# A change to a kernel

A Trainium2 kernel in raw Bass. Each change is traced through the code before it is run; then its result is given, and at the end why.

## The inputs

From the reference program:

~~~python
kernel_name = 'mk_gnn_resnorm_d4_gnn_r8_1d0580'
~~~

The reference program's inputs, by name, type and shape:

~~~text
x: float32 [6250, 64]
src: int32 [206250]
dst: int32 [206250]
edge_attr_16: float32 [206250, 16]
edge_attr_32: float32 [206250, 32]
L0_gnn_W1: float32 [160, 64]
L0_gnn_b1: float32 [64]
L0_gnn_W2: float32 [64, 64]
L0_gnn_b2: float32 [64]
L1_gnn_W_l: float32 [64, 64]
L1_gnn_b_l: float32 [64]
L1_gnn_W_r: float32 [64, 64]
L1_gnn_b_r: float32 [64]
L1_gnn_W_e: float32 [16, 64]
L1_gnn_att: float32 [4, 16]
L1_gnn_bias: float32 [64]
L1_gnn_gamma: float32 [64]
L1_gnn_beta: float32 [64]
L2_gnn_W: float32 [64, 64]
L2_gnn_a: float32 [128]
~~~

## The kernel

This version passes the check below. Parts that the changes do not touch are left out, as marked.

~~~python
import numpy as np
import concourse.bass as bass
from concourse import mybir
from contextlib import ExitStack
F32 = mybir.dt.float32
BF16 = mybir.dt.bfloat16
I32 = mybir.dt.int32
ALU = mybir.AluOpType
ACT = mybir.ActivationFunctionType
AX = mybir.AxisListType.X
P = 128
N = 6250
E = 206250
D = 64
HEADS = 4
B = 7
Q = 4
# ... lines 18 to 26 left out
KN = -(-N // P)
KP = KN + 1
NP = KP * P
NREST = N - (KN - 1) * P
HI = -(-(N + 1) // P)
# ... lines 32 to 44 left out
SG = 4
SB = -(-(ETILES + N - 1) // P)
NS = SB * P
# ... lines 48 to 53 left out
HALF_W = HI * P
BUILD = {"mlp": (48, 200, 4, 0), "gatv2": (8, 200, 2, 608)}
BUILT = [BUILD[a][3] + (BUILD[a][1] - BUILD[a][0]) * BUILD[a][2] for a in ("mlp", "gatv2")]
assert BUILT[0] == BUILD["gatv2"][3] and BUILT[1] * OCTET == NS
# ... lines 58 to 60 left out
assert PORTIONS[-1][0] + PORTIONS[-1][1] == SB
LOAD_AT, HOT_AT, GROUPS_AT, KEYS_AT = (tuple(a + 8 * h for h in range(5)) for a in (8, 10, 11, 15))
# ... lines 63 to 68 stand in the diff
        self.name, self.gathered, self.window, self.attr, self.heads = name, gathered, window, attr, heads
        self.gather_table, self.window_table = gather_table, window_table
        self.msg = D + heads
        self.row = D + 2 * heads
        self.parts = 3 if window == D else 1
        self.win_dt = BF16 if self.parts == 3 else F32
def in_slot(slot):
    return 16 * sum(min(B, ETILES - n * B) for n in range(slot, NB, GQ))
class Batch:
    def __init__(self, loop, c):
        self.loop, self.c = loop, c
        self.q = c % Q
        self.n = loop * U + c
        self.turn = loop * (U // Q) + c // Q
        self.gq = c % GQ
        self.gturn = loop * (U // GQ) + c // GQ
        self.four, self.fours = c // FOUR % 2, loop * (U // FOUR) + c // FOUR
        self.eights = loop * (U // (2 * FOUR)) + c // (2 * FOUR)
# ... lines 87 to 90 left out
    def used(self, back=0):
# ... lines 92 to 96 left out
    def tiles(self):
# ... lines 98 to 102 left out
def wait(eng, sem, count):
    if not isinstance(count, int) or count > 0:
        eng.wait_ge(sem, count)
# ... lines 106 to 110 left out
def load_windows(nc, eng, L, S, win, win_in, b, tiles):
# ... lines 112 to 114 left out
    for j, base in zip(tiles, bases):
        eng.dma_start(win[:, b.q, j, :], L.window_table[bass.ds(base, P), :]).then_inc(win_in[b.q], 16)
# ... lines 117 to 129 left out
def edge_pass(nc, L, S, hist):
# ... lines 131 to 135 left out
    ctx = ExitStack()
    with ctx:
        def sb(name, shape, dt=F32):
            return ctx.enter_context(nc.sbuf_tensor(f"{L.name}_{name}", shape, dt))
        def pb(name, shape):
            return ctx.enter_context(nc.psum_tensor(f"{L.name}_{name}", shape, F32))
        def sem(name):
            return ctx.enter_context(nc.semaphore(f"{L.name}_{name}"))
# ... lines 144 to 176 left out
        if hist:
            count_ps = pb("count_ps", [P, 512])
# ... lines 179 to 181 left out
            step_in = sb("step_in", [SB, P])
            step_run = sb("step_run", [SB, P])
# ... lines 184 to 189 stand in the diff
            tile_of = S["work"][:, :, :].rearrange("p k f -> p (k f)")[:, 0:PORTION * P].rearrange("p (b e) -> p b e", e=P)
            scratch = S["masks"][:, :, :, :].rearrange("p r a e -> p (r a e)").bitcast(BF16)
# ... lines 192 to 196 left out
        banks = [build_ps, count_ps] if hist else [build_ps]
        build_of = [bank[:, 0:OCTET * HI].rearrange("p (h e) -> p h e", e=OCTET) for bank in banks]
# ... lines 199 to 232 left out
        stored = [sem(f"stored{q}") for q in range(Q)]
# ... lines 234 to 258 left out
        tails_in, turned, turns_copied, scanned = sem("tails_in"), sem("turned"), sem("turns_copied"), sem("scanned")
        back, back_copied, chain_t = sem("back"), sem("back_copied"), sem("chain_t")
# ... lines 261 to 265 left out
        if hist:
# ... lines 267 to 270 left out
            step_turned, step_found, step_stored = sem("step_turned"), sem("step_found"), sem("step_stored")
# ... lines 272 to 278 stand in the diff
            return per_batch > 0 and (not isinstance(b.n, int) or build_from <= b.n < build_end)
# ... lines 280 to 295 left out
        def _(sp):
# ... lines 297 to 302 left out
            def step(i):
# ... lines 304 to 316 left out
                if o.exists():
                    wait(sp, sums_copied, o.used())
                    sp.dma_start(Tv[bass.ds(o.n, 1), :, :].rearrange("a p w -> p (a w)"),
                                 out_rows[:, o.q, :]).then_inc(stored[o.q], 16)
# ... lines 321 to 350 left out
            def load_tails():
                end = PASS_TAILS[-1][0] + PASS_TAILS[-1][1]
                for n in range(end - Q, end):
                    sp.wait_ge(stored[n % Q], Batch(0, n).landed())
# ... lines 355 to 359 left out
            def load_steps(n):
                for h, (k, m) in enumerate(PORTIONS):
                    if n == LOAD_AT[h]:
# ... lines 363 to 366 left out
                        sp.dma_start(tile_of[:, 0:m, :].rearrange("p b e -> p (b e)"),
                                     S["step_of"][k * P:(k + m) * P].unsqueeze(0).to_broadcast([P, m * P])
                                     ).then_inc(tiles_in, 16)
# ... lines 370 to 392 left out
            for n in range(NB - Q, NB):
                sp.wait_ge(stored[n % Q], Batch(0, n).landed())
# ... lines 395 to 400 left out
        def _(pool):
# ... lines 402 to 411 left out
            for r in range(RA):
                pool.wait_ge(back_copied, max(g + 1 for g, some in enumerate(backs) if any(row == r for _, row in some)))
# ... lines 414 to 418 left out
        def _(dve):
# ... lines 420 to 437 left out
            def add_gathered(b):
# ... lines 439 to 445 left out
                made = z[b.q % 2][:, 0:B * w]
# ... lines 447 to 488 left out
            def count_nodes(n):
# ... lines 490 to 492 left out
                if 0 <= g < len(COUNT_GROUPS):
                    wait(dve, nodes_counted, g - 1)
                    k, m = COUNT_GROUPS[g]
                    for e in range(m):
                        nc.vector.tensor_scalar(node_lo[:, g % 2, e, :], S["iota"][:, :], step_lo[:, k + e:k + e + 1], None,
                                                ALU.is_equal)
                        last = nc.vector.tensor_scalar(node_hi[:, g % 2, e, :], S["iota"][:, 0:HI], step_hi[:, k + e:k + e + 1],
                                                       step_edges[:, k + e:k + e + 1], ALU.is_equal, ALU.mult)
# ... lines 501 to 507 stand in the diff
                p, d = i + (-1), i + (-2)
# ... lines 509 to 534 left out
            def carry_tails(n):
# ... lines 536 to 541 left out
                if not soft and n == scan_at:
                    dve.wait_ge(turns_copied, len(turns))
                    v.memset(state[:, 0:1], 0.0)
                    v.tensor_tensor_scan(state[:, 1:TA + 1], through[0:M, 0:TA], tail_sums, 0.0, ALU.mult, ALU.add
                                         ).then_inc(scanned, 1)
# ... lines 547 to 557 left out
                if soft and n == scan_at + 2:
# ... lines 559 to 563 left out
                    v.tensor_tensor_scan(state[:, 1:TA + 1], gate, tail_sums, 0.0, ALU.mult, ALU.add
                                         ).then_inc(scanned, 1)
# ... lines 566 to 576 left out
            def step_work(n):
# ... lines 578 to 596 left out
                for h, (k, m) in enumerate(PORTIONS):
                    if n == HOT_AT[h]:
                        dve.wait_ge(tiles_in, 16 * (h + 1))
# ... lines 600 to 628 left out
        def _(act):
            def copy_sums(b):
                wait(act, sums_made, b.used())
                wait(act, stored[b.q], b.landed_before())
# ... lines 633 to 663 left out
            def copy_tails(n):
                if 0 <= n - turns_at < len(turns):
                    to, _, t0, k, j0, m = turns[n - turns_at]
                    act.wait_ge(turned, n - turns_at + 1)
# ... lines 668 to 676 left out
                if 0 <= n - backs_at < len(backs):
                    some = backs[n - backs_at]
                    act.wait_ge(back, n - backs_at + 1)
# ... lines 680 to 687 left out
                    last.then_inc(back_copied, 1)
            def copy_cols(n):
                for h, q, g in step_groups(n):
                    act.wait_ge(groups_made, q + 1)
                    for to, a in ((S["src_lo"][:, q * P:(q + 1) * P], 0), (S["keys"][:, q * P:(q + 1) * P], 1),
# ... lines 693 to 695 left out
                        act.activation(to, group_cols(q)[:, a * P:(a + 1) * P], ACT.Copy).then_inc(cols_copied, 1)
# ... lines 697 to 724 left out
        def _(pe):
            ident = S["ident"]
# ... lines 727 to 754 left out
            def turn_logits(b):
# ... lines 756 to 758 left out
                pe.transpose(lt_in[(b.q + 1) % 2], logits[:, b.q, :], ident[:, :]).then_inc(logits_turned, 1)
# ... lines 760 to 786 left out
            def count_nodes(n):
                g = n - COUNT_AT - 1
                if 0 <= g < len(COUNT_GROUPS):
# ... lines 790 to 792 left out
                    m = COUNT_GROUPS[g][1]
                    for e in range(m):
                        last = pe.matmul(count_ps[0:HI, 0:P], node_hi[:, g % 2, e, :], node_lo[:, g % 2, e, :],
# ... lines 796 to 801 stand in the diff
                wait(pe, hots_made, octet(b, k + 1))
# ... lines 803 to 858 left out
            def turn_tails(n):
                if 0 <= n - turns_at < len(turns):
# ... lines 861 to 870 left out
                    last.then_inc(turned, 1)
                if 0 <= n - backs_at < len(backs):
                    pe.wait_ge(scanned, 1)
                    pe.wait_ge(turns_copied, len(turns))
                    wait(pe, back_copied, n - backs_at)
                    for j, (a, r) in enumerate(backs[n - backs_at]):
                        last = pe.transpose(build_ps[:, j * M:(j + 1) * M], a[:, r * P:(r + 1) * P], ident[0:M, 0:M])
                    last.then_inc(back, 1)
# ... lines 879 to 887 left out
class Chain:
    def __init__(self, eng, sem):
        self.eng, self.sem, self.count = eng, sem, 0
    def __call__(self, instruction):
        instruction.then_inc(self.sem, 1)
        self.count += 1
        self.eng.wait_ge(self.sem, self.count)
def prepare(nc, L, S, A):
    ctx = ExitStack()
    with ctx:
        def sb(name, shape, dt=F32):
            return ctx.enter_context(nc.sbuf_tensor("prep_" + name, shape, dt))
        def sem(name):
            return ctx.enter_context(nc.semaphore("prep_" + name))
# ... lines 902 to 920 left out
        turned = [ctx.enter_context(nc.psum_tensor(f"prep_turned{n}", [P, SG * P], F32)) for n in range(2)]
# ... lines 922 to 940 left out
        scores_ps = ctx.enter_context(nc.psum_tensor("prep_scores", [P, 512], F32))
        w3T = sb("w3T", [D, D])
        w3_turned, w3_copied, scores_made = sem("w3_turned"), sem("w3_copied"), sem("scores_made")
# ... lines 944 to 950 stand in the diff
            (S["w2"][:, :], A["L0_gnn_W2"]),
            (S["b2"][:, :], A["L0_gnn_b2"].unsqueeze(0).to_broadcast([P, D])),
            (S["wlr"][:, 0:D], A["L1_gnn_W_l"]),
            (S["wlr"][:, D:2 * D], A["L1_gnn_W_r"]),
            (S["bias1"][:, 0:D], A["L1_gnn_b_l"].unsqueeze(0).to_broadcast([P, D])),
            (S["bias1"][:, D:2 * D], A["L1_gnn_b_r"].unsqueeze(0).to_broadcast([P, D])),
            (S["att_bc"][:, :], A["L1_gnn_att"].rearrange("h c -> (h c)").unsqueeze(0).to_broadcast([P, D])),
            (S["bias"][:, :], A["L1_gnn_bias"].unsqueeze(0).to_broadcast([P, D])),
            (S["gamma"][:, :], A["L1_gnn_gamma"].unsqueeze(0).to_broadcast([P, D])),
            (S["beta"][:, :], A["L1_gnn_beta"].unsqueeze(0).to_broadcast([P, D])),
# ... lines 961 to 965 left out
        def _(sp):
# ... lines 967 to 989 left out
            sp.dma_start(S["first_dram"][NTP:NTP + 1].unsqueeze(0), one_int[0:1, 0:1]).then_inc(bounds_out, 16)
            sp.dma_start(S["last_dram"][0:1].unsqueeze(0), one_int[0:1, 1:2]).then_inc(bounds_out, 16)
# ... lines 992 to 1009 left out
            sp.dma_start(S["base_row"][0:1, :], S["first_dram"][0:NTP].unsqueeze(0)).then_inc(back_in, 16)
# ... lines 1011 to 1051 left out
                    in_=tile_f[:, r:r + 1], in_offset=None).then_inc(S["steps_spread"], 16)
        @block.vector
        def _(dve):
# ... lines 1055 to 1080 left out
            for n, r in enumerate(jobs):
                m = min(SG, RB - r)
                dve.wait_ge(turned_made, n + 1)
                v.tensor_copy(S["src_cols"][:, r * P:(r + m) * P], turned[n % 2][:, 0:m * P]).then_inc(src_copied, 1)
# ... lines 1085 to 1123 left out
        def _(act):
# ... lines 1125 to 1133 left out
            act.activation(f["src"][:, :, :], rows["src"][:, :, :], ACT.Copy).then_inc(src_made, 1)
            act.wait_ge(rel_ready, 1)
            act.activation(rel_bf[:, :, :], f["rel"][:, :, :], ACT.Copy).then_inc(rel_made, 1)
# ... lines 1137 to 1142 left out
        def _(pe):
# ... lines 1144 to 1150 left out
            pe.transpose(scores_ps[0:RB, P:2 * P], f["dst"][:, :, P - 1], S["ident"][:, :]).then_inc(borders_turned, 1)
# ... lines 1152 to 1154 left out
            for n, r in enumerate(jobs):
                m = min(SG, RB - r)
                wait(pe, src_copied, n - 1)
                for j in range(m):
                    last = pe.transpose(turned[n % 2][:, j * P:(j + 1) * P], f["src"][:, r + j, :], S["ident"][:, :])
# ... lines 1160 to 1163 left out
            pe.transpose(scores_ps[0:D, 0:D], S["w3"][:, 0:D], S["ident"][0:D, 0:D]).then_inc(w3_turned, 1)
            pe.wait_ge(w3_copied, 1)
            pe.matmul(scores_ps[0:D, P:P + 2], w3T[:, :], S["a2"][:, :], start=True, stop=True
                      ).then_inc(scores_made, 1)
# ... lines 1168 to 1174 stand in the diff
            return ctx.enter_context(nc.semaphore("rank_" + name))
        self.nc, self.S = nc, S
# ... lines 1177 to 1192 stand in the diff
        chain(v.tensor_tensor(self.first[:, :], self.last[:, :], S["degree"][:, :], ALU.subtract))
        chain(v.tensor_scalar(self.first[:, :], self.first[:, :], 1.0, None, ALU.add))
        for e, t in ((self.first, self.tile_f), (self.last, self.tile_l)):
# ... lines 1196 to 1201 stand in the diff
                                     op0=ALU.mult, op1=ALU.add))
# ... lines 1203 to 1213 stand in the diff
class Projection:
    def __init__(self, nc, ctx, name, S, jobs):
        self.nc, self.S, self.jobs = nc, S, jobs
        self.turned = [ctx.enter_context(nc.psum_tensor(f"{name}_turned{n}", [D, SG * P], F32)) for n in range(2)]
        self.out = [ctx.enter_context(nc.psum_tensor(f"{name}_out{n}", [P, 512], F32)) for n in range(2)]
        self.lhsT = ctx.enter_context(nc.sbuf_tensor(name + "_lhsT", [D, 2, SG * P], F32))
        self.turned_made = ctx.enter_context(nc.semaphore(name + "_turned_made"))
        self.turned_copied = ctx.enter_context(nc.semaphore(name + "_turned_copied"))
        self.product_made = ctx.enter_context(nc.semaphore(name + "_product_made"))
        self.product_used = ctx.enter_context(nc.semaphore(name + "_product_used"))
    def on_tensor(self, pe, numbers):
        for n in numbers:
            _, k, m, source, _, _ = self.jobs[n]
            wait(pe, self.turned_copied, n - 1)
            for j in range(m):
                last = pe.transpose(self.turned[n % 2][:, j * P:(j + 1) * P], source[:, k + j, :],
                                    self.S["ident"][:, :])
            last.then_inc(self.turned_made, 1)
        for n in numbers:
            _, k, m, _, weights, cols = self.jobs[n]
            pe.wait_ge(self.turned_copied, n + 1)
            wait(pe, self.product_used, n - 1)
            for j in range(m):
                last = pe.matmul(self.out[n % 2][:, j * cols:(j + 1) * cols], self.lhsT[:, n % 2, j * P:(j + 1) * P],
                                 weights, start=True, stop=True)
            last.then_inc(self.product_made, 1)
# ... lines 1240 to 1246 left out
    def on_vector(self, dve, numbers, evacuate):
        for n in numbers:
            _, k, m, _, _, cols = self.jobs[n]
            dve.wait_ge(self.product_made, n + 1)
            evacuate(k, m, self.out[n % 2][:, 0:m * cols].rearrange("p (k w) -> p k w", k=m)
                     ).then_inc(self.product_used, 1)
    def numbers(self, kind, chunk):
        return [n for n, j in enumerate(self.jobs) if j[0] == (kind, chunk)]
CHUNK = 2 * SG
CHUNKS = [(k, min(CHUNK, KP - k)) for k in range(0, KP, CHUNK)]
NCH = len(CHUNKS)
# ... lines 1258 to 1262 left out
class Tables:
    def __init__(self, nc, ctx, L, S, projection):
        self.nc, self.L, self.S, self.projection = nc, L, S, projection
        n = L.name
        self.table = ctx.enter_context(nc.sbuf_tensor(n + "_table", [P, 2, CHUNK, L.cols], F32))
        self.filled = ctx.enter_context(nc.semaphore(n + "_filled"))
        self.stored = [ctx.enter_context(nc.semaphore(f"{n}_table_out{q}")) for q in range(2)]
        self.stores = 2
        if L.parts == 3:
            self.parts = ctx.enter_context(nc.sbuf_tensor(n + "_parts", [P, 2, CHUNK, 3 * L.window], BF16))
            self.rounded = ctx.enter_context(nc.semaphore(n + "_rounded"))
            self.left = ctx.enter_context(nc.semaphore(n + "_left"))
    def on_vector(self, dve, c):
        v, L, q = self.nc.vector, self.L, c % 2
        k0, m0 = CHUNKS[c]
        def evacuate(k, m, product):
            out = self.table[:, q, k - k0:k - k0 + m, :]
            if L.bias is None:
                return v.tensor_copy(out, product)
            return v.tensor_tensor(out, product, bc(L.bias, 1, [P, m, L.cols]), ALU.add)
        wait(dve, self.stored[q], 16 * self.stores * (c // 2))
        self.projection.on_vector(dve, self.projection.numbers("table", c), evacuate)
        dve.wait_ge(self.projection.product_used, self.projection.numbers("table", c)[-1] + 1)
        dve.sem_inc(self.filled, 1)
        if L.parts == 3:
            g, w = L.gathered, L.window
            left = self.table[:, q, 0:m0, g:g + w]
            for part in range(2):
                out = left if part == 0 else self.parts[:, q, 0:m0, 2 * w:3 * w]
                dve.wait_ge(self.rounded, 2 * c + part + 1)
                v.tensor_tensor(out, left, self.parts[:, q, 0:m0, part * w:(part + 1) * w], ALU.subtract
                                ).then_inc(self.left, 1)
    def on_scalar(self, act, c):
        L, q = self.L, c % 2
# ... lines 1297 to 1299 left out
        act.wait_ge(self.filled, c + 1)
        wait(act, self.stored[q], 16 * self.stores * (c // 2))
        for part in range(2):
            if part:
                act.wait_ge(self.left, 2 * c + 1)
            act.activation(self.parts[:, q, 0:m0, part * w:(part + 1) * w], self.table[:, q, 0:m0, g:g + w],
                           ACT.Copy).then_inc(self.rounded, 1)
    def store(self, eng, c):
        L, q = self.L, c % 2
        k0, m0 = CHUNKS[c]
        g, w = L.gathered, L.window
        eng.wait_ge(self.filled, c + 1)
        eng.dma_start(node_view(L.gather_table)[:, k0:k0 + m0, :], self.table[:, q, 0:m0, 0:g]
                     ).then_inc(self.stored[q], 16)
        if L.parts == 3:
            eng.wait_ge(self.left, 2 * (c + 1))
            eng.dma_start(node_view(L.window_table)[:, k0:k0 + m0, :], self.parts[:, q, 0:m0, :]
                         ).then_inc(self.stored[q], 16)
        else:
            with self.nc.allow_non_contiguous_dma(reason="a column of the window table"):
                eng.dma_start(node_view(L.window_table)[:, k0:k0 + m0, :], self.table[:, q, 0:m0, g:g + w]
                             ).then_inc(self.stored[q], 16)
    def all_stored(self, sp):
        for q in range(2):
            sp.wait_ge(self.stored[q], 16 * self.stores * len(range(q, NCH, 2)))
class Kept:
    def __init__(self, nc, ctx, L, S, projection):
# ... lines 1327 to 1332 stand in the diff
        self.projection.on_vector(dve, numbers, lambda k, m, product: self.nc.vector.tensor_copy(H[:, k:k + m, D:D + 2], product))
        dve.wait_ge(self.projection.product_used, numbers[-1] + 1)
        dve.sem_inc(self.filled, 1)
    def on_scalar(self, act, c):
# ... lines 1337 to 1356 stand in the diff
    T, C = S["T_" + L.name], S["C_" + L.name]
    ctx = ExitStack()
    with ctx:
        def sb(name, shape, dt=F32):
            return ctx.enter_context(nc.sbuf_tensor(f"{L.name}_d_{name}", shape, dt))
        def sem(name):
            return ctx.enter_context(nc.semaphore(f"{L.name}_d_{name}"))
# ... lines 1364 to 1383 left out
            shifted, weighed = sem("shifted"), sem("weighed")
# ... lines 1385 to 1391 stand in the diff
        done = L.index + 1
        centred, squared, squares_summed, root_done = sem("centred"), sem("squared"), sem("squares_summed"), sem("root")
# ... lines 1394 to 1400 stand in the diff
            scale = sb("scale", [P, D])
            bn_ps = [ctx.enter_context(nc.psum_tensor(f"gatv2_bn_ps{n}", [P, CHUNK * D], F32)) for n in range(2)]
            rows_ready, sum_made, bn_centred, bn_squared = (sem("rows_ready"), sem("sum_made"), sem("bn_centred"),
# ... lines 1404 to 1409 stand in the diff
        if nxt.window:
            jobs = []
            for c in range(NCH + 1):
                if L.name == "mlp" and c < NCH:
                    k0, m0 = CHUNKS[c][0], min(CHUNKS[c][1], K - CHUNKS[c][0])
                    jobs += [(("w2", c), k, min(SG, k0 + m0 - k), nodes, S["w2"][:, :], D)
                             for k in range(k0, k0 + m0, SG)]
                if L.name != "mlp" and c < NCH:
                    jobs += table_jobs(nxt, S, c)
                if L.name == "mlp" and c > 0:
                    jobs += table_jobs(nxt, S, c - 1)
            projection = Projection(nc, ctx, L.name + "_d", S, jobs)
            made = (Kept if L.name == "gatv2" else Tables)(nc, ctx, nxt, S, projection)
        else:
            made = projection = None
            x_stored, steps_in = sem("x_stored"), sem("steps_in")
        block = ctx.enter_context(nc.Block())
# ... lines 1427 to 1435 left out
        def _(sp):
# ... lines 1437 to 1439 left out
            for c in range(NCH):
                sp.dma_start(into[:, span(c), :], node_view(C)[:, span(c), :]).then_inc(carry_in[c], 16)
            if not nxt.window:
                sp.wait_ge(back_copied, len(backs))
                for row, s, n in step_parts(S):
                    sp.dma_start(row, S["step_of"][s:s + n].unsqueeze(0).to_broadcast([P, n])).then_inc(steps_in, 16)
                tiles, last = S["tiles_by_half"], SB - 1
                sp.dma_start(tiles[:, 0:P], S["step_of"].rearrange("(c s) -> c s", s=P)).then_inc(steps_in, 16)
                sp.dma_start(tiles[0:last, P:2 * P], S["step_of"][1:1 + last * P].rearrange("(c s) -> c s", s=P)
                             ).then_inc(steps_in, 16)
                sp.dma_start(tiles[last:last + 1, P:2 * P - 1], S["step_of"][NS - P + 1:NS].unsqueeze(0)
# ... lines 1451 to 1456 stand in the diff
                else:
                    k, m = CHUNKS[c]
                    sp.wait_ge(x_ready, c + 1)
                    sp.dma_start(node_view(nxt.gather_table)[:, k:k + m, :], X[:, k:k + m, :]).then_inc(x_stored, 16)
            if made:
                made.all_stored(sp)
            else:
                sp.wait_ge(x_stored, 16 * NCH)
# ... lines 1465 to 1472 stand in the diff
                        out=node_sums[:, k * L.row:(k + 1) * L.row], out_offset=None, in_=T,
# ... lines 1474 to 1477 left out
            pool.wait_ge(back_copied, len(backs))
# ... lines 1479 to 1484 left out
            for c in range(NCH):
# ... lines 1486 to 1493 stand in the diff
                    pe.wait_ge(wide_made, 1)
                wait(pe, copied, n - 1)
                for j in range(m):
                    last = pe.transpose(ps[n % 2][0:M, j * k:(j + 1) * k], src[0:k, c, j0 + j, 0:M],
                                        S["ident"][0:k, 0:k])
                last.then_inc(turned, 1)
            pe.wait_ge(scanned, 1)
            pe.wait_ge(copied, len(turns))
            for n, (src, m) in enumerate(backs):
# ... lines 1503 to 1505 left out
                last.then_inc(back, 1)
# ... lines 1507 to 1517 left out
            if made:
                for c in range(NCH + 1):
                    if L.name == "mlp" and c < NCH:
                        pe.wait_ge(summed, c + 1)
                        projection.on_tensor(pe, projection.numbers("w2", c))
                    t = c - 1
# ... lines 1524 to 1529 stand in the diff
                act.wait_ge(turned, n + 1)
                act.activation(
                    dst[:, t0:t0 + k * B].rearrange("f (n b) -> f b n", b=B)[:, j0:j0 + m, :],
                    ps[n % 2][0:M, 0:m * k].rearrange("f (b n) -> f b n", b=m), ACT.Copy
                ).then_inc(copied, 1)
# ... lines 1535 to 1538 left out
            for n, (src, m) in enumerate(backs):
                act.wait_ge(back, n + 1)
                part, to = (slice(0, M), slice(0, M)) if src is state else (slice(D, M), slice(M, L.row))
                act.activation(rows[:, 0:m, to], ps[n % 2][:, 0:m * P].rearrange("p (r f) -> p r f", r=m)[:, :, part],
                               ACT.Copy).then_inc(back_copied, 1)
# ... lines 1544 to 1558 left out
            for c in range(NCH + 2):
# ... lines 1560 to 1571 left out
                if c < NCH and L.name == "mlp":
                    projection.on_scalar(act, projection.numbers("w2", c))
                if made and c - 2 >= 0:
                    made.on_scalar(act, c - 2)
                if made and 0 <= c - 1 < NCH:
                    projection.on_scalar(act, projection.numbers("table", c - 1))
# ... lines 1578 to 1589 stand in the diff
                v.memset(top[:, NT:NTP], 0.0)
                v.memset(state[:, NT:NTP], 0.0)
                chain(v.tensor_scalar(gate[:, :], through, 1.0, BIG, ALU.subtract, ALU.mult))
                dve.wait_ge(copied, len(turns))
# ... lines 1594 to 1601 left out
                v.tensor_tensor_scan(state[:, TA + 1:NT], gate[:, 0:TR - 1], tail_sums[:, 0:TR - 1],
                                     state[:, TA:TA + 1], ALU.mult, ALU.add).then_inc(scanned, 1)
# ... lines 1604 to 1659 left out
            def combine(c):
# ... lines 1661 to 1667 left out
                if L.name == "mlp":
                    v.tensor_tensor(nodes[:, s, :], sums[:, s, :], into[:, s, :], ALU.add).then_inc(summed, 1)
# ... lines 1670 to 1679 left out
            def add_projected(c):
                s = span(c)
                m, own = s.stop - s.start, into[:, s, :]
                dve.wait_ge(summed, c + 1)
# ... lines 1684 to 1709 left out
            else:
                chain(v.memset(state[:, NT:NTP], 0.0))
                dve.wait_ge(copied, len(turns))
                v.tensor_tensor_scan(state[:, TA + 1:NT], through[:, 0:TR - 1], tail_sums[:, 0:TR - 1],
                                     state[:, TA:TA + 1], ALU.mult, ALU.add).then_inc(scanned, 1)
# ... lines 1715 to 1733 left out
SPAN_HALVES, UNITS, LAG, RING = 4, 7, 9, 12
# ... lines 1735 to 1745 left out
class Unit:
    def __init__(self, m, u):
        self.number, self.h = m * UNITS + u, m % CHUNKS_EACH * UNITS + u
        self.on_vector = u in DVE_UNITS
        before = m * len(DVE_UNITS) + sum(w < u for w in DVE_UNITS)
        self.of_its_kind = before if self.on_vector else self.number - before
# ... lines 1752 to 1755 left out
def soft_layer(nc, L, S, nxt):
    J, CE, SW = len(SOFT_SPANS), CHUNKS_EACH, SPAN_HALVES * P
    ctx = ExitStack()
    with ctx:
        def sb(name, shape, dt=F32):
            return ctx.enter_context(nc.sbuf_tensor(f"gsoft_{name}", shape, dt))
        def pb(name):
            return ctx.enter_context(nc.psum_tensor(f"gsoft_{name}", [P, 512], F32))
        def sem(name):
            return ctx.enter_context(nc.semaphore(f"gsoft_{name}"))
# ... lines 1766 to 1779 left out
        tiles, before, gates = S["tiles_by_half"], sb("before", [SB, P]), sb("gates_made", [SB, P])
# ... lines 1781 to 1783 left out
        scores = sb("scores", [P, SB])
        squares, norm, back, scale = sb("squares", [D, 1]), sb("norm", [P, 1]), sb("back", [P, 1]), sb("scale", [P, 1])
# ... lines 1786 to 1796 left out
        tiles_in, gates_made, gates_stored = sem("tiles_in"), sem("gates_made"), sem("gates_stored")
# ... lines 1798 to 1816 left out
        block = ctx.enter_context(nc.Block())
# ... lines 1818 to 1829 left out
        def span(c):
            k, m = CHUNKS[c]
# ... lines 1832 to 1834 left out
        TIMES = (J - 1) * CE + LAG + CE + 3 + STORE_AT[-1][0]
# ... lines 1836 to 1846 stand in the diff
            sp.dma_start(before[0:1, 0:1], S["step_of"][0:1].unsqueeze(0)).then_inc(tiles_in, 16)
            blocks = S["blocks"].rearrange("p (s h e) -> p s h e", s=SB, e=P)
            def load(n):
                j, c = n // CE, n % CE
                h, q = SOFT_SPANS[j]
                on_pool, on_vector = units_before(UNITS * max(0, n - RING + 1))
                wait(sp, heavy_made, on_pool)
                wait(sp, finished, on_vector)
# ... lines 1855 to 1871 left out
            for c in range(NCH):
                sp.dma_start(into[:, span(c), :], node_view(S["merged"])[:, span(c), :]).then_inc(into_in[c], 16)
            for row, s, n in step_parts(S):
                sp.dma_start(row, S["step_of"][s:s + n].unsqueeze(0).to_broadcast([P, n])).then_inc(steps_in, 16)
            for c in range(NCH):
                k, m = CHUNKS[c]
                sp.wait_ge(x_ready[c % 2], c // 2 + 1)
                sp.dma_start(node_view(nxt.gather_table)[:, k:k + m, :], X[:, k:k + m, :]).then_inc(x_stored, 16)
# ... lines 1880 to 1882 left out
        def _(pool):
# ... lines 1884 to 1902 left out
            def store(j, c):
                h = SOFT_SPANS[j][0] + c
                pool.wait_ge(rows_copied, j + 1)
                pool.indirect_dma_start(
                    out=S["merged"], out_offset=bass.IndirectOffsetOnAxis(ap=home[:, h:h + 1], axis=0),
                    in_=rows[:, j % 2, c * W:(c + 1) * W], in_offset=None, bounds_check=NP - 1, oob_is_err=False
                ).then_inc(rows_out[j % 2], 16)
# ... lines 1910 to 1941 left out
        def _(pe):
            ident = S["ident"]
            def add(m, u):
# ... lines 1945 to 1948 left out
                pe.wait_ge(finished if unit.on_vector else heavy_made, unit.of_its_kind + 1)
# ... lines 1950 to 1962 left out
            def spread_columns(j):
# ... lines 1964 to 1968 left out
                for q in range(SOFT_SPANS[j][1]):
                    last = pe.matmul(score_ps[:, q * P:(q + 1) * P], scores8[:, j % 2, q:q + 1].to_broadcast([P, P]),
                                     ident[:, :], start=True, stop=True)
                last.then_inc(spread_made, 1)
            def turn_merged(j):
# ... lines 1974 to 1978 left out
                                     start=True, stop=True)
# ... lines 1980 to 1986 stand in the diff
            last.then_inc(tiles_turned, 1)
# ... lines 1988 to 2007 left out
        def _(act):
# ... lines 2009 to 2026 left out
            for n, m, u in units(0, TIMES):
# ... lines 2028 to 2034 left out
                if (n - LAG - CE - 2) % CE == 0 and u == 0 and 0 <= j < J:
# ... lines 2036 to 2038 left out
                    act.activation(rows[:, j % 2, 0:q * W], turned_ps[:, 0:q * W], ACT.Copy).then_inc(rows_copied, 1)
# ... lines 2040 to 2051 left out
        def _(dve):
            v = nc.vector
            chain = Chain(dve, chain_v)
            def prepare_nodes():
# ... lines 2056 to 2065 left out
                chain(v.tensor_scalar(back[:, :], norm[:, :], 1e-30, 16.2, ALU.max, ALU.mult))
                chain(v.reciprocal(scale[:, :], back[:, :]))
                chain(v.tensor_scalar(place[:, :], a, scale[:, 0:1], 0.5, ALU.mult, ALU.add))
                for chunk in range(2):
                    mark(chunk)
# ... lines 2071 to 2077 stand in the diff
                    mark(chunk)
                chain(v.tensor_copy(home_f[:, :], turned_ps[:, P:P + SB]))
# ... lines 2080 to 2085 left out
                chain(v.tensor_scalar(one_level[:, :], S["ones"][:, :], back[:, 0:1], 1.0 / P, ALU.mult, ALU.mult))
# ... lines 2087 to 2090 left out
                chain(v.tensor_scalar(minus_last[:, :, :], bc(S["ident"][0:D, 0:D], 1, [D, 2, D]), ends[0:D, 0:1], None,
                                      ALU.subtract))
# ... lines 2093 to 2110 left out
            def cap(j):
                w = width(j)
                dve.wait_ge(levels_counted, (j + 1) * HI)
# ... lines 2114 to 2124 left out
            def carry_tops(j):
# ... lines 2126 to 2129 left out
                wait(dve, drop_made, (j - 1) * HI)
# ... lines 2131 to 2153 left out
            def merge(j):
                w = width(j)
                dve.wait_ge(added, (j + 1) * HI)
# ... lines 2157 to 2217 left out
SLOTS = 5
# ... lines 2219 to 2234 left out
def mean_layer(nc, L, S, out):
    H = SB
    ctx = ExitStack()
    with ctx:
        def sb(name, shape, dt=F32):
            return ctx.enter_context(nc.sbuf_tensor(f"{L.name}_{name}", shape, dt))
        def sem(name):
            return ctx.enter_context(nc.semaphore(f"{L.name}_{name}"))
        X, left = S["X"], S["work"]
        parts = sb("parts", [P, KN, 3 * W], BF16)
        block = sb("block", [P, SLOTS, HI, P], BF16)
        tiles = S["tiles_by_half"]
# ... lines 2247 to 2267 left out
        turned, homes_made = sem("turned"), sem("homes_made")
        chain_v, placed = sem("chain_v"), sem("placed")
        multiplied, parts_added, joins_made = sem("multiplied"), sem("parts_added"), sem("joins_made")
        joined, copied = sem("joined"), sem("copied")
# ... lines 2272 to 2286 left out
        def _(pool):
# ... lines 2288 to 2300 left out
            def store(c):
                pool.wait_ge(normal, c + 1)
                pool.indirect_dma_start(
                    out=out, out_offset=bass.IndirectOffsetOnAxis(ap=home[:, c:c + 1], axis=0),
                    in_=result[:, c % OLD_Q, :], in_offset=None, bounds_check=N - 1, oob_is_err=False
                ).then_inc(finished[c % OLD_Q], 16)
# ... lines 2307 to 2314 left out
        def _(pe):
# ... lines 2316 to 2326 left out
                last = pe.matmul(turned_ps[:, a * P:a * P + H], tiles[:, a * P:(a + 1) * P], S["ident"][0:H, 0:H],
                                 start=True, stop=True)
            last.then_inc(turned, 1)
            pe.wait_ge(ones_set, 1)
            for c in range(H):
                pe.wait_ge(block_in[c % SLOTS], 16 * (c // SLOTS + 1))
                wait(pe, parts_added, c - 1)
                counts = block[:, c % SLOTS, :, :]
# ... lines 2335 to 2456 left out
def build(nc, A, out):
# ... lines 2458 to 2465 left out
    ctx = ExitStack()
    with ctx:
        def sb(name, shape, dt=F32):
            return ctx.enter_context(nc.sbuf_tensor(name, shape, dt))
        row = D + 2 * HEADS
        S = {
            "X": sb("X", [P, KP, D]), "work": sb("work", [P, KN, D]),
            "src_cols": sb("src_cols", [P, NTP], I32), "rel_bf": sb("rel_bf", [P, RB, P], BF16),
            "base_row": sb("base_row", [1, NTP], I32),
            "iota": sb("iota", [P, P], BF16), "lanes": sb("lanes", [P, P], BF16), "lanes2": sb("lanes2", [P, 2, P], BF16),
            "ident": sb("ident", [P, P]), "ident_bf": sb("ident_bf", [P, P], BF16),
            "tri": sb("tri", [HI, HI]), "ones": sb("ones", [P, P]), "counts": sb("counts", [HI, P]),
# ... lines 2478 to 2496 left out
        for L in layers:
# ... lines 2498 to 2502 left out
        for L, weights, cols, bias in zip(layers, ("w1", "wlr", "w3"), (2 * D, 2 * D, 2), ("bias0", "bias1", None)):
# ... lines 2504 to 2506 left out
        for n, L in enumerate(layers[:2]):
# ... lines 2508 to 2544 left out
~~~

## The check

Each version is built for the chip and then run in the instruction-level simulator with its race detector on. The run must end, and the outputs must be finite and agree with the reference within bounds. A version can fail by a data race, a semaphore race, a deadlock, NaN or inf, wrong values, a read of memory that it has not written, or a refusal by the build. The simulator fills memory that was never written with NaN and refuses most reads of bytes that still belong to an earlier tile.

## Change 1, to the kernel above

~~~diff
--- before.py
+++ after.py
@@ -63,6 +63,7 @@
 LOADS, GROUPS_EACH = 7, 4
 COUNT_AT = 202
 COUNT_GROUPS = [(k, min(OCTET, SB - k)) for k in range(0, SB, OCTET)]
+RANK_AT = tuple(COUNT_AT + len(COUNT_GROUPS) + k for k in (3, 4, 6, 7))
 class Layer:
     def __init__(self, index, name, gathered, window, attr, heads, gather_table, window_table):
         self.index = index
@@ -184,6 +185,7 @@
             step_last = sb("step_last", [SB, P])
             step_carry = sb("step_carry", [P, SB + 1])
             first_tile = sb("first_tile", [1, SB], I32)
+            ranks = Rank(nc, ctx, S, count_ps)
             minus_steps = sb("minus_steps", [1, SB], BF16)
             minus_lanes = sb("minus_lanes", [1, P], BF16)
             tile_lane = sb("tile_lane", [P, PORTION])
@@ -272,7 +274,7 @@
             tiles_in, rows_in, tiles_hot = sem("tiles_in"), sem("rows_in"), sem("tiles_hot")
             groups_made, cols_copied, keys_made = sem("groups_made"), sem("cols_copied"), sem("keys_made")
         lg_ready = (logits_ready if H > 1 else act_done) if soft else None
-        block = ctx.enter_context(nc.Block())
+        block = ctx.enter_context(nc.Block(no_gpsimd_drain=True))
         start = 56 if hist else 24 if per_batch else GQ
         assert not per_batch or (U * per_batch) % (2 * HALF_OCTETS) == 0
         def builds(b):
@@ -501,7 +503,14 @@
                     last.then_inc(nodes_hot, 1)
                 if g == len(COUNT_GROUPS) + 1:
                     dve.wait_ge(nodes_counted, len(COUNT_GROUPS))
-                    nc.vector.tensor_copy(S["counts"][:, :], count_ps[0:HI, 0:P])
+                    chain(nc.vector.tensor_copy(S["counts"][:, :], count_ps[0:HI, 0:P]))
+                    ranks.scan_counts(chain)
+                if n == RANK_AT[1]:
+                    ranks.add_before(dve, chain)
+                if n == RANK_AT[3]:
+                    ranks.find_tiles(dve, chain)
+                if n == RANK_AT[3] + 1:
+                    ranks.find_rows(chain)
             def step(i):
                 if not soft and (i + 1).exists():
                     one_hots(i + 1)
@@ -796,6 +805,10 @@
                                          start=g == 0 and e == 0, stop=g == len(COUNT_GROUPS) - 1 and e == m - 1,
                                          skip_group_check=True)
                     last.then_inc(nodes_counted, 1)
+                if n == RANK_AT[0]:
+                    ranks.sum_rows(pe)
+                if n == RANK_AT[2]:
+                    ranks.turn(pe)
             def build_octet(b, k):
                 if hist and isinstance(b.n, int) and b.n == build_from and k == 0:
                     pe.wait_ge(cols_copied, 3 * SB)
@@ -944,7 +957,7 @@
         jobs_t = [j for c in range(NCH) for j in table_jobs(L, S, c)]
         projection = Projection(nc, ctx, "prep_p", S, jobs_t)
         made = Tables(nc, ctx, L, S, projection)
-        block = ctx.enter_context(nc.Block())
+        block = ctx.enter_context(nc.Block(no_gpsimd_drain=True))
         full_r, full_q = EFULL // P, EFULL % P
         jobs = list(range(0, RB, SG))
         params = [
@@ -1168,7 +1181,7 @@
             pe.wait_ge(carries_made, 1)
             pe.transpose(scores_ps[:, 2 * P:2 * P + RB], ends[:, :], S["ident"][0:RB, 0:RB]).then_inc(carries_turned, 1)
 class Rank:
-    def __init__(self, nc, ctx, S):
+    def __init__(self, nc, ctx, S, ps):
         def sb(name, shape, dt=F32):
             return ctx.enter_context(nc.sbuf_tensor("rank_" + name, shape, dt))
         def sem(name):
@@ -1177,16 +1190,20 @@
         self.ones, self.upto, self.before = sb("ones", [HI, P]), sb("upto", [HI, P]), sb("before", [HI, 1])
         self.last, self.first, self.whole = sb("last", [P, HI]), sb("first", [P, HI]), sb("whole", [P, HI], I32)
         self.tile_l, self.tile_f, self.batch = sb("tile_l", [P, HI]), sb("tile_f", [P, HI]), sb("batch", [P, HI])
-        self.ps = ctx.enter_context(nc.psum_tensor("rank_ps", [P, 512], F32))
+        self.ps = ps
         self.scanned, self.summed, self.added, self.turned = sem("scanned"), sem("summed"), sem("added"), sem("turned")
-    def on_vector(self, dve, chain, ranked):
+    def scan_counts(self, chain):
         v, S = self.nc.vector, self.S
         chain(v.memset(self.ones[:, :], 1.0))
         v.tensor_tensor_scan(self.upto[:, :], self.ones[:, :], S["counts"][:, :], 0.0, ALU.mult, ALU.add
                              ).then_inc(self.scanned, 1)
+    def add_before(self, dve, chain):
+        v = self.nc.vector
         dve.wait_ge(self.summed, 1)
         chain(v.tensor_copy(self.before[:, :], self.ps[0:HI, 0:1]))
         v.tensor_scalar(self.upto[:, :], self.upto[:, :], self.before[:, 0:1], None, ALU.add).then_inc(self.added, 1)
+    def find_tiles(self, dve, chain):
+        v, S = self.nc.vector, self.S
         dve.wait_ge(self.turned, 1)
         v.tensor_copy(S["degree"][:, :], self.ps[:, P:P + HI])
         chain(v.tensor_scalar(self.last[:, :], self.ps[:, 2 * P:2 * P + HI], 1.0, float(NT * P - 1), ALU.subtract, ALU.min))
@@ -1196,6 +1213,8 @@
             chain(v.tensor_scalar(self.whole[:, :], e[:, :], 1.0 / P, 127.0 / 256.0, ALU.mult, ALU.subtract))
             chain(v.tensor_copy(t[:, :], self.whole[:, :]))
         v.tensor_tensor(S["spans"][:, :], self.tile_l[:, :], self.tile_f[:, :], ALU.is_gt)
+    def find_rows(self, chain):
+        v, S = self.nc.vector, self.S
         chain(v.tensor_scalar(self.whole[:, :], self.tile_l[:, :], 1.0 / B, 3.0 / B, ALU.mult, ALU.subtract))
         chain(v.tensor_copy(self.batch[:, :], self.whole[:, :]))
         chain(v.scalar_tensor_tensor(out=self.last[:, :], in0=self.tile_l[:, :], scalar=-float(P), in1=self.last[:, :],
@@ -1203,11 +1222,13 @@
         chain(v.scalar_tensor_tensor(out=self.last[:, :], in0=self.last[:, :], scalar=float(B), in1=self.tile_l[:, :],
                                      op0=ALU.mult, op1=ALU.add))
         v.scalar_tensor_tensor(out=S["last_row"][:, :], in0=self.batch[:, :], scalar=float(P * B - B),
-                               in1=self.last[:, :], op0=ALU.mult, op1=ALU.add).then_inc(ranked, 1)
-    def on_tensor(self, pe):
+                               in1=self.last[:, :], op0=ALU.mult, op1=ALU.add)
+    def sum_rows(self, pe):
+        pe.wait_ge(self.scanned, 1)
+        pe.matmul(self.ps[0:HI, 0:1], self.S["tri"][:, :], self.upto[:, P - 1:P], start=True, stop=True
+                  ).then_inc(self.summed, 1)
+    def turn(self, pe):
         ps, S, upto = self.ps, self.S, self.upto
-        pe.wait_ge(self.scanned, 1)
-        pe.matmul(ps[0:HI, 0:1], S["tri"][:, :], upto[:, P - 1:P], start=True, stop=True).then_inc(self.summed, 1)
         pe.wait_ge(self.added, 1)
         pe.transpose(ps[:, P:P + HI], S["counts"][:, :], S["ident"][0:HI, 0:HI])
         pe.transpose(ps[:, 2 * P:2 * P + HI], upto[:, :], S["ident"][0:HI, 0:HI]).then_inc(self.turned, 1)
@@ -1327,6 +1348,8 @@
         self.nc, self.L, self.S, self.projection = nc, L, S, projection
         self.filled = ctx.enter_context(nc.semaphore("gat_filled"))
         self.stored = ctx.enter_context(nc.semaphore("gat_scores_out"))
+        self.turned, self.copied = (ctx.enter_context(nc.semaphore("gat_scores_" + n)) for n in ("turned", "copied"))
+        self.score_rows = ctx.enter_context(nc.sbuf_tensor("gat_score_rows", [KP, P], F32))
     def on_vector(self, dve, c):
         numbers = self.projection.numbers("table", c)
         H = scored_nodes(self.S)
@@ -1337,20 +1360,29 @@
         k, m = CHUNKS[c]
         act.wait_ge(self.filled, c + 1)
         act.activation(scored_nodes(self.S)[:, k:k + m, 0:D], self.S["X"][:, k:k + m, :], ACT.Copy)
-    def store(self, eng, c):
-        k, m = CHUNKS[c]
-        eng.wait_ge(self.filled, c + 1)
-        with self.nc.allow_non_contiguous_dma(reason="a column of scores"):
-            eng.dma_start(node_view(self.L.window_table)[:, k:k + m, :], scored_nodes(self.S)[:, k:k + m, D + 1:D + 2]
-                          ).then_inc(self.stored, 16)
-    def all_stored(self, eng):
-        eng.wait_ge(self.stored, 16 * NCH)
+    def turn_scores(self, pe, ps):
+        pe.wait_ge(self.filled, NCH)
+        pe.transpose(ps[0:KP, 0:P], scored_nodes(self.S)[:, 0:KP, D + 1], self.S["ident"][:, :]).then_inc(self.turned, 1)
+    def copy_scores(self, act, ps):
+        act.wait_ge(self.turned, 1)
+        act.activation(self.score_rows[:, :], ps[0:KP, 0:P], ACT.Copy).then_inc(self.copied, 1)
+    def store_scores(self, eng):
+        eng.wait_ge(self.copied, 1)
+        eng.dma_start(self.L.window_table.rearrange("(k p) w -> k (p w)", p=P), self.score_rows[:, :]
+                      ).then_inc(self.stored, 16)
+        eng.wait_ge(self.stored, 16)
 def scored_nodes(S):
     return S["masks"][:, :, :, :].rearrange("p r a e -> p (r a e)")[:, 0:KP * (D + 2)].rearrange("p (k w) -> p k w", w=D + 2)
 def node_view(table):
     return table.rearrange("(k p) w -> p k w", p=P)
 def spread(ap, w):
     return bc(ap, 2, [ap.shape[0], ap.shape[1], w])
+def load_tiles(sp, S, loaded):
+    tiles, last = S["tiles_by_half"], SB - 1
+    sp.dma_start(tiles[:, 0:P], S["step_of"].rearrange("(c s) -> c s", s=P)).then_inc(loaded, 16)
+    sp.dma_start(tiles[0:last, P:2 * P], S["step_of"][1:1 + last * P].rearrange("(c s) -> c s", s=P)).then_inc(loaded, 16)
+    sp.dma_start(tiles[last:SB, P:2 * P - 1], S["step_of"][NS - P + 1:NS].unsqueeze(0)).then_inc(loaded, 16)
+    sp.dma_start(tiles[last:SB, 2 * P - 1:2 * P], S["step_of"][NS - 1:NS].unsqueeze(0)).then_inc(loaded, 16)
 def dense(nc, L, S, nxt):
     soft = L.heads > 0
     H, M, K = L.heads, L.msg, KN
@@ -1385,7 +1417,7 @@
         ps = [ctx.enter_context(nc.psum_tensor(f"{L.name}_c_ps{n}", [P, SG * P], F32)) for n in range(2)]
         tails_in, wide_made, turned, copied = sem("tails_in"), sem("wide_made"), sem("turned"), sem("copied")
         chain_v, tops_shifted, faded, scanned = sem("chain_v"), sem("tops_shifted"), sem("faded"), sem("scanned")
-        back, back_copied, ranked = sem("back"), sem("back_copied"), sem("ranked")
+        back, back_copied = sem("back"), sem("back_copied")
         carry_in = [sem(f"carry_in{c}") for c in range(NCH)]
         fetched = [S[f"fetched{c}"] for c in range(NCH)]
         scattered = S["scattered"]
@@ -1394,7 +1426,6 @@
         x_ready = sem("x_ready")
         if L.name == "mlp":
             summed = sem("summed")
-            ranks = Rank(nc, ctx, S)
         if L.name == "gatv2":
             shifted_x = sb("shifted_x", [P, K, D])
             mean = sb("mean", [P, D])
@@ -1404,6 +1435,7 @@
                                                             sem("bn_squared"))
             squares_made, var_made, scale_made = sem("squares_made"), sem("var_made"), sem("scale_made")
             gelu_in, gelu_out = sem("gelu_in"), sem("gelu_out")
+            tiles_loaded = sem("tiles_loaded")
         if L.name == "gat":
             neg = sb("neg", [P, K, D])
             elu_in, clipped, elu_out = sem("elu_in"), sem("clipped"), sem("elu_out")
@@ -1451,6 +1483,11 @@
                              ).then_inc(steps_in, 16)
                 sp.dma_start(tiles[last:last + 1, 2 * P - 1:2 * P], S["step_of"][NS - 1:NS].unsqueeze(0)
                              ).then_inc(steps_in, 16)
+            if L.name == "gatv2":
+                load_tiles(sp, S, tiles_loaded)
+                sp.wait_ge(tiles_loaded, 16 * 4)
+                made.store_scores(sp)
+                return
             for c in range(NCH):
                 if made:
                     made.store(sp, c)
@@ -1465,8 +1502,6 @@
                 sp.wait_ge(steps_in, 16 * 7)
         @block.gpsimd
         def _(pool):
-            if L.name == "mlp":
-                pool.wait_ge(ranked, 1)
             def fetch(blocks):
                 for k in blocks:
                     pool.indirect_dma_start(
@@ -1486,8 +1521,6 @@
                 pool.wait_ge(fetched[c], 16 * (span(c).stop - span(c).start) * done)
         @block.tensor
         def _(pe):
-            if L.name == "mlp":
-                ranks.on_tensor(pe)
             pe.wait_ge(tails_in, 16)
             for n, (_, (src, c), _, k, j0, m) in enumerate(turns):
                 if soft and src is wide:
@@ -1524,6 +1557,8 @@
                     if t >= 0:
                         pe.wait_ge(x_ready, t + 1)
                         projection.on_tensor(pe, projection.numbers("table", t))
+            if L.name == "gatv2":
+                made.turn_scores(pe, ps[0])
         @block.scalar
         def _(act):
             for n, (dst, _, t0, k, j0, m) in enumerate(turns):
@@ -1578,12 +1613,12 @@
                 if c < NCH:
                     act.wait_ge(centred, c + 1)
                     act.activation(X[:, span(c), :], nodes[:, span(c), :], ACT.Square).then_inc(squared, 1)
+            if L.name == "gatv2":
+                made.copy_scores(act, ps[0])
         @block.vector
         def _(dve):
             v = nc.vector
             chain = Chain(dve, chain_v)
-            if L.name == "mlp":
-                ranks.on_vector(dve, chain, ranked)
             def scan_soft():
                 dve.wait_ge(tails_in, 16)
                 widen(v, L, wide[0:k_rest, 0, :, :], tails[0:k_rest, 0, :, :]).then_inc(wide_made, 1)
@@ -1836,11 +1871,6 @@
         @block.sync
         def _(sp):
             last = SB - 1
-            sp.dma_start(tiles[:, 0:P], S["step_of"].rearrange("(c s) -> c s", s=P)).then_inc(tiles_in, 16)
-            sp.dma_start(tiles[0:last, P:2 * P], S["step_of"][1:1 + last * P].rearrange("(c s) -> c s", s=P)
-                         ).then_inc(tiles_in, 16)
-            sp.dma_start(tiles[last:SB, P:2 * P - 1], S["step_of"][NS - P + 1:NS].unsqueeze(0)).then_inc(tiles_in, 16)
-            sp.dma_start(tiles[last:SB, 2 * P - 1:2 * P], S["step_of"][NS - 1:NS].unsqueeze(0)).then_inc(tiles_in, 16)
             sp.dma_start(before[1:SB, :], S["step_of"][P - 1:P - 1 + last * P].rearrange("(c s) -> c s", s=P)
                          ).then_inc(tiles_in, 16)
             sp.dma_start(before[0:1, 1:P], S["step_of"][0:P - 1].unsqueeze(0)).then_inc(tiles_in, 16)
@@ -1980,7 +2010,6 @@
                 last.then_inc(merged_turned, 1)
             pe.wait_ge(squared, 1)
             pe.matmul(open_weight[0][:, 0:1], S["ones"][0:D, :], squares[:, :], start=True, stop=True).then_inc(normed, 1)
-            pe.wait_ge(tiles_in, 16 * 7)
             for a in range(2):
                 last = pe.matmul(turned_ps[:, a * P:a * P + SB], tiles[:, a * P:(a + 1) * P], ident[0:SB, 0:SB],
                                  start=True, stop=True)
@@ -2071,7 +2100,7 @@
                 dve.wait_ge(tiles_turned, 1)
                 chain(v.tensor_tensor(node_f[:, :], start_of[:, :], turned_ps[:, 0:SB], ALU.subtract))
                 v.tensor_copy(node[:, :], node_f[:, :]).then_inc(placed, 1)
-                dve.wait_ge(tiles_in, 16 * 7)
+                dve.wait_ge(tiles_in, 16 * 3)
                 chain(v.tensor_tensor(gates[:, :], tiles[:, 0:P], before[:, :], ALU.subtract))
                 v.tensor_scalar(gates[:, :], gates[:, :], 1.0, BIG, ALU.subtract, ALU.mult).then_inc(gates_made, 1)
                 for chunk in range(2, CE):
~~~

### Trace

1. The diff, in order.
 - `RANK_AT` is new. `ranks = Rank(nc, ctx, S, count_ps)` moves into the hist edge pass, adding about 2.2 KB per partition and four semaphores.
 - Two blocks take `no_gpsimd_drain=True`: edge pass and prepare.
 - DVE `count_nodes` chains the counts copy and calls four rank parts. PE `count_nodes` calls two.
 - `Rank` takes `ps` and is split. `rank_ps` and `ranked` go.
 - `Kept` gains `turned`, `copied` and `score_rows` [50, 128]. Its per-chunk column stores become one transpose, one copy and one DMA.
 - `load_tiles` runs in the gatv2 dense block under `tiles_loaded`. SP then returns early.
 - mlp dense loses its ranks and the Pool wait.
 - `soft_layer` loses four tile loads and PE's `tiles_in` wait. DVE's wait falls from 16*7 to 16*3.

2. Numbers. KN = 49, KP = 50, HI = 49. `BUILT[1]` = 608 + 192*2 = 992 and `BUILT[1] * OCTET == NS`. With SB = 62, NS = 7936, so OCTET = 8. `COUNT_GROUPS` has ceil(62/8) = 8 entries. `RANK_AT` = 202 + 8 + (3, 4, 6, 7) = (213, 214, 216, 217). ETILES = 1612 over B = 7 gives NB = 231, so every rank step lies among the batches. The calls of `count_nodes` are left out. Its `g` comparisons already need integer n, and the new tests sit outside the `0 <= g` block.

3. Can the rank steps deadlock the two queues? The last count group is posted by PE at n = 210 (g = n - 203 = 7). DVE reads it at g = 9, where n = 211 if its g is n - 202 (that line is left out).
 - PE at 213 waits `scanned`, posted by DVE at 211.
 - DVE at 214 waits `summed`, from PE at 213.
 - PE at 216 waits `added`, from DVE at 214.
 - DVE at 217 waits `turned`, from PE at 216.
 DVE always waits on PE's previous step, the same lag as `dve.wait_ge(nodes_counted, len(COUNT_GROUPS))`. PE waits two steps back. Every edge points to an earlier step, so these waits form no cycle.

4. Is `count_ps` free for the rank? It serves the builder through `banks = [build_ps, count_ps]` until batch 200 (`BUILD["mlp"]`), then the counts. At 211 `chain(tensor_copy(S["counts"], count_ps...))` completes before the memset and the scan, and the scan raises `scanned`. PE's `pe.wait_ge(self.scanned, 1)` therefore puts its write to `ps[0:HI, 0:1]` after the DVE read. Its `start=True` clears bits only, and the counts are already out. At 214 the read of `ps[0:HI, 0:1]` is chained before `added`, and the transposes wait `added`. At 217 `turned` comes from the second transpose; matmuls complete in order. The visible tail transposes write `build_ps`. Lines 861-870, where turns pick their bank, are left out.

5. DVE hazards inside the rank. The scan writes `upto` with no chain, and `add_before` rewrites it. Is that ordered? scan → `scanned` → PE matmul → `summed` → DVE covers both write-after-write and PE's read of column 127. `before` is chained before its use as a scalar. In `find_tiles` the degree copy is unchained, but the chained `last` follows it on the FIFO engine before `first` reads degree. `spans` is unchained; `find_rows` writes `whole`, `batch` and `last`, none of them read by it. `last_row` loses `.then_inc(ranked, 1)`, and its reader is Pool in the next block. The flag exempts Pool, not DVE, so the block end still separates them. `chain` in the edge pass is defined in left-out lines (`chain_t` exists), as is the writer of `S["tri"]`.

6. Operands. The matmul takes lhsT [49,49] and rhs [49,1] into [49,1]. The transposes take [49,128] into [128,49] at columns 128..176 and 256..304 of a 512-column bank. All are fp32. No printed line forbids them.

7. The dropped Pool drain. What outlives each block? Prepare's Pool body ends with `in_=tile_f[:, r:r+1] ... .then_inc(S["steps_spread"], 16)`, and `@block.vector` follows at once. No Pool wait follows it. The semaphore lives in S, so it is meant to be met in a later block. If `tile_f` is a prepare buffer, its bytes are handed to the edge pass while a scatter may still read them. Did the removed drain close that? The Trainium skill's PSUM page says a drain waits for the engine to go idle, and its DMA page gives the completion semaphore as the ordering for DMAs. Engine idleness is not DMA completion, so on those statements the drain was not the guard. Whether SP waits on `steps_spread`, or what lies over those bytes, is left out. The same holds for the edge pass: its carry scatters are counted by `S["scattered"]`, which dense takes up. Pool compute with no semaphore would be exposed too, and none is printed. This remains the open place.

8. `Kept`. Seven chunks each raise `filled`. PE's `wait_ge(self.filled, NCH)` = 7 comes after its projection loop. The input `scored_nodes[:, 0:50, D+1]` is [128,50] with step 66 along the partition, the identity is [128,128] and the output is `ps[0][0:50, 0:128]`. Are all 50 columns written? The chunks cover 0..49, and the old store read the same 50. Could pad rows hold NaN? The projection already transposes X group by group through PE, pad rows included.

9. Is `ps[0]` free of ACT's reads of the backs? Pool waits `back_copied` before scattering and before the later fetches, these fetches feed DVE's combine, and that feeds x and then `filled`. The path is transitive. ACT writes columns 0:D beside it, which are different bytes. `copy_scores` waits `turned` after all of ACT's earlier work. The DMA waits `copied`. `"(k p) w -> k (p w)"` on NP = 6400 rows with w = 1 is [50,128], matching `score_rows`. The table's row count is left out; NP = KP*P is the natural one. Node k*128+p gets element (k,p), as in `node_view`.

10. SP's early return in gatv2 skips `made.store` and `all_stored`. `store_scores` waits `stored` ≥ 16 for its single DMA. `tiles_loaded` gets four increments of 16 and is waited at 64, the total, so partial counts do no harm.

11. Tiles. [0:61] takes 61*128 values from offset 1. Row 61 takes 127 values from NS-127, then one. These are the removed statements but for the semaphore. `step_of` is complete before the mlp counts used it. In soft, `tiles_in` keeps three `before` loads, matching 16*3. PE reads only `tiles`, loaded a block earlier. The storage behind `S["tiles_by_half"]` is left out. mean_layer uses it beside X and work, which speaks for its own bytes.

12. Space. Growth is about 2.2 KB in the edge pass and 512 B in gatv2 dense. The totals cannot be formed. PSUM shrinks by one bank in mlp dense.

13. Weighing. No printed line yields a fault. The riskiest new access is PE reusing `count_ps`, closed by `pe.wait_ge(self.scanned, 1)` behind the chained copy. The residual risk is a race over memory reused after the undrained Pool work of step 7. After it come hidden space totals and hidden `count_ps` users. The forecast is a pass.

Verdict before the run: it passes the check (chance of passing: 71 in 100).

### Result

The version failed with a data race.

~~~text
RaceCondition: Single-core race (core 0)
WRITE(mlp_attrT) without proper synchronization with prior op READ(prep_tile_at) that updates steps_spread to 16, but this WRITE only waited on steps_spread >= 0. The current op is SDMA packets on HWDGE queue of SP (qSPDynamicHW) engines 0,1,2,3,4,5,6,7,8,9,10,11,12,13,14,15 (#52 on engine 0).
Prior Instruction I-145 :  PL DMACopy out=[dt.float32@step_tile_set:[[1, 8192], [1, 1]]] in=[dt.float32@prep_tile_f_set:[[13, 128], [1, 1]], dt.int32@prep_tile_at_set:[[13, 128], [1, 1]], R[Pool_last_index_143]] queue=qPoolDynamic mode=Copy oob_is_err=True cce_op=AluOpType.bypass single_packet=False ant_dge_precooked=False  update:S[steps_spread]+=16
Current Instruction I-631 :  SP DMACopy out=[dt.float32@mlp_attrT_set:[[2048, 128], [1, 1024]]] in=[dt.float32@in_attr_rows_32_set:[[1024, 128], [1, 1024]]] queue=qSPDynamicHW mode=Copy oob_is_err=True cce_op=AluOpType.bypass single_packet=False ant_dge_precooked=True  update:S[mlp_attr_in0]+=16
~~~

## Trying a fix

Step 7 found it: I-145's `steps_spread` scatter still reads `prep_tile_at` when SP's I-631, which waited only for 0, loads `mlp_attrT` over those bytes. `prepare` needs its drain back. The edge pass has the same flag, likely exposing its carry scatters' sources; both are restored.

~~~diff
--- before.py
+++ after.py
@@ -275,5 +275,5 @@
             groups_made, cols_copied, keys_made = sem("groups_made"), sem("cols_copied"), sem("keys_made")
         lg_ready = (logits_ready if H > 1 else act_done) if soft else None
-        block = ctx.enter_context(nc.Block(no_gpsimd_drain=True))
+        block = ctx.enter_context(nc.Block())
         start = 56 if hist else 24 if per_batch else GQ
         assert not per_batch or (U * per_batch) % (2 * HALF_OCTETS) == 0
@@ -958,5 +958,5 @@
         projection = Projection(nc, ctx, "prep_p", S, jobs_t)
         made = Tables(nc, ctx, L, S, projection)
-        block = ctx.enter_context(nc.Block(no_gpsimd_drain=True))
+        block = ctx.enter_context(nc.Block())
         full_r, full_q = EFULL // P, EFULL % P
         jobs = list(range(0, RB, SG))
~~~

The kernel before the change passed with both blocks in this form and with the same scatter at the end of `prepare`, so the reported pair should be ordered again. The patch adds no count, buffer or semaphore. A second fault may have been hidden, because the run stopped before the moved rank steps, the score transpose and the earlier tile loads. Their printed waits hold together; the storage behind `tiles_by_half` is the main doubt. Chance of passing: 77 in 100.

The patched version passed the check.

The run confirms that restoring both drains cures the reported race; the patched version was not run on a chip. Only the drain of `prepare` can order the reported pair: `mlp_attrT` is loaded inside the edge pass, before that block's own end. The try's "Step 7 found it" holds for the scatter only, since that step had set the drain aside, and its "still reads" goes further than the message, which reports a missing order. The edge-pass hunk rests on left-out lines, as the try's "likely" admits, so it may be more order than needed. The patch gives up the change's skipped Pool drain in both blocks; the moved rank steps, score transpose and tile loads stay.

## Why change 1 failed

A buffer read by a Pool-issued DMA may be overwritten from another engine or DMA queue only once the write is ordered after that read: in the check, for example, by the DMA's semaphore, as the message says, or by the block's Pool drain, as the passing versions show. Before the change that drain protected the index buffer in the check.

The DMA page names the completion semaphore; whether the drain covers SDMA reads on a chip is not settled there. The failing version is exposed there: an overwritten offset can misdirect the scatter. Actual overlap is untested.

The trace in hindsight. Step 7 went wrong. It found the undrained scatter and asked the right question, then answered "Engine idleness is not DMA completion, so on those statements the drain was not the guard." That a drain may be too weak on a chip does not make it irrelevant to the checker. No other order was named in its place. The step looked at `tile_f`; the message names the index buffer `prep_tile_at`, whose operand stands in left-out lines.

The doubt that step 7 extended to the edge pass stays open: the patched version restores both drains at once, so no run shown tells whether that one was needed. Step 13's "No printed line yields a fault" falls with step 7, and so does its ranking of the `count_ps` reuse as the riskiest access. The recounted figures hold: 213, 214, 216, 217 for `RANK_AT`, 231 batches, and 2204 bytes per partition for the rank buffers.

To carry over. When a change removes the Pool drain at a block's end, list each Pool-issued DMA that no wait in the block covers. Then find the wait or other order that protects its source, index and destination buffers before their space is reused.
